# A change to a kernel

A Trainium2 kernel in raw Bass. Each change is traced through the code before it is run; then its result is given, and at the end why.

## The inputs

From the reference program:

~~~python
kernel_name = 'mk_adj_ffn_d2_adj_r2_6bbaa2'
~~~

The reference program's inputs, by name, type and shape:

~~~text
x: float32 [128, 128, 128]
adj: int32 [128, 128, 128]
L0_gnn_W: float32 [128, 128]
L0_gnn_a_1: float32 [128, 1]
L0_gnn_a_2: float32 [128, 1]
L0_gnn_a_12: float32 [128, 128]
L0_gnn_W_1: float32 [128, 128]
L0_gnn_W_2: float32 [128, 128]
L0_ffn_weight: float32 [128, 128]
L0_ffn_bias: float32 [128]
L1_gnn_W: float32 [128, 128]
L1_gnn_a: float32 [256, 1]
L1_ffn_Wr: float32 [128, 8]
L1_ffn_br: float32 [8]
L1_ffn_W1: float32 [8, 128, 256]
L1_ffn_b1: float32 [8, 256]
L1_ffn_W2: float32 [8, 256, 128]
L1_ffn_b2: float32 [8, 128]
L1_ffn_gamma: float32 [128]
L1_ffn_beta: float32 [128]
~~~

## The kernel

This version passes the check below. Parts that the changes do not touch are left out, as marked.

~~~python
from contextlib import ExitStack
import concourse.bass as bass
from concourse import mybir
F32 = mybir.dt.float32
BF16 = mybir.dt.bfloat16
I32 = mybir.dt.int32
ALU = mybir.AluOpType
ACT = mybir.ActivationFunctionType
AX = mybir.AxisListType
GRAPHS, P, D = 128, 128, 128
GRP = 4
W = GRP * D
NG = GRAPHS // GRP
UN = 4
# ... lines 15 to 23 left out
class Frames:
    def __init__(self, it, k, count, body):
        self.it, self.k, self.count, self.body = it, k, count, body
    def live(self, lag):
        return self.body or 0 <= self.it * UN + self.k - lag < self.count
    def group(self, lag=0):
        return self.it * UN + (self.k - lag)
    def pair(self, lag=0):
        return self.it * (UN // 2) + (self.k - lag) // 2
    def past(self, lag, n):
        return self.body or self.it * UN + self.k - lag >= n
    def slot(self, lag, n):
        return (self.k - lag) % n
def run_frames(eng, step, last_lag, history, ahead=0):
    first = -(-(last_lag + history) // UN)
    last = NG // UN - ahead
    assert first < last
    for t in range(first * UN):
        step(Frames(t // UN, t % UN, NG, False))
    with eng.Fori(first, last) as it:
        for k in range(UN):
            step(Frames(it, k, NG, True))
    for t in range(last * UN, NG + last_lag):
        step(Frames(t // UN, t % UN, NG, False))
# ... lines 48 to 55 left out
class Rstd:
    STEPS = 14
    def __init__(self, nc, m, done):
        self.nc, self.m, self.done = nc, m, done
    def step(self, n, pair, rstd, shift, stats=None):
        v, m, done = self.nc.vector, self.m, self.done
        stats = m.stats if stats is None else stats
        mean, squares = stats[:, :, 1], stats[:, :, 2]
        if n:
            v.wait_ge(done, pair * self.STEPS + n)
        if n == 0:
            i = v.tensor_scalar(m.var[:, :], squares, 1.0 / D, EPS, ALU.mult, ALU.add)
        elif n == 1:
            i = v.tensor_scalar(m.nhv[:, :], squares, -0.5 / D, -0.5 * EPS, ALU.mult, ALU.add)
        elif n == 2:
            i = v.tensor_scalar(m.seed[:, :], m.var[:, :].bitcast(I32), -0.5, RSQRT_SEED, ALU.mult, ALU.add)
        elif n < 12:
            y = [m.seed[:, :].bitcast(F32), m.ra[:, :], m.rb[:, :], rstd]
            a, b = y[n // 3 - 1], y[n // 3]
            if n % 3 == 0:
                i = v.tensor_tensor(m.rt[:, :], a, a, ALU.mult)
            elif n % 3 == 1:
                i = v.tensor_tensor(m.rt[:, :], m.rt[:, :], m.nhv[:, :], ALU.mult)
            else:
                i = v.scalar_tensor_tensor(b, m.rt[:, :], 1.5, a, ALU.add, ALU.mult)
        elif n == 12:
            i = v.tensor_tensor(m.rt[:, :], mean, rstd, ALU.mult)
        else:
            i = v.tensor_scalar(shift, m.rt[:, :], -1.0, 1.0, ALU.mult, ALU.add)
        i.then_inc(done, 1)
# ... lines 86 to 88 left out
def make_weights(nc, m, a):
    with ExitStack() as ctx:
        s_in = ctx.enter_context(nc.semaphore("w_in"))
        s_pe = ctx.enter_context(nc.semaphore("w_product"))
        s_dve = ctx.enter_context(nc.semaphore("w_copied"))
        block = ctx.enter_context(nc.Block())
# ... lines 95 to 131 left out
            pe.wait_ge(s_in, N_IN)
            pe.matmul(bank(0, D), raw[0], m.centre, start=True, stop=True)
            pe.transpose(bank(1, D), raw[3], m.ident)
            pe.transpose(bank(2, D), raw[4], m.ident)
            pe.matmul(bank(3, D), raw[5], m.centre, start=True, stop=True)
            pe.matmul(bk[:, 4, 0:2 * D], m.centre, m.w12_in, start=True, stop=True)
            pe.matmul(bank(5, D), m.centre, raw[5], start=True, stop=True)
            pe.matmul(bank(6, EXPERTS), m.centre, wr_in, start=True, stop=True).then_inc(s_pe, 1)
            pe.wait_ge(s_dve, 1)
            pe.matmul(bank(0, D), a12T, wcT, start=True, stop=True)
            pe.matmul(bank(1, D), m.centre, wfT, start=True, stop=False)
            pe.matmul(bank(1, D), m.one_row[:, 0:D], m.bias_less[:, :], start=False, stop=True)
            pe.matmul(bank(2, D), wc1T, asb, start=True, stop=True)
            pe.matmul(bank(3, D), wc1T, adb, start=True, stop=True).then_inc(s_pe, 1)
            pe.wait_ge(s_dve, 2)
            pe.matmul(bank(0, D), wcT, b_s, start=True, stop=False)
            pe.matmul(bank(0, D), a1b, wcT, start=False, stop=True).then_inc(s_pe, 1)
        @block.vector
        def _(v):
            chain = m.small
            n = [0]
            def after(i):
                n[0] += 1
                i.then_inc(chain, 1)
                v.wait_ge(chain, n[0])
            v.wait_ge(s_in, N_IN)
            after(v.memset(zero, 0.0))
            for to, j, scale in ((a1b, 0, 1.0 / D), (a2b, 1, 1.0 / D), (asb, 2, -1.0), (adb, 3, -1.0)):
                after(v.tensor_scalar(to, zero, vecs[:, j:j + 1], scale, ALU.add, ALU.mult))
            after(v.tensor_scalar(m.bias_less[:, :], bias_row, 1.0, None, ALU.subtract))
            after(v.memset(m.xv[:, :, :, 2 * D:], 1.0))
            after(v.memset(m.ones[:, :], 1.0))
            v.wait_ge(s_pe, 1)
            after(v.tensor_copy(wcT, bank(0, D)))
            after(v.tensor_copy(a12T, bank(1, D)))
            after(v.tensor_copy(wfT, bank(2, D)))
            after(v.tensor_copy(wc1T, bank(3, D)))
            after(v.tensor_copy(m.w12[:, :], bk[:, 4, 0:2 * D]))
            after(v.tensor_copy(m.wc[:, :], bank(5, D)))
            after(v.tensor_scalar(m.wr[:, :], bank(6, EXPERTS), 1.0 / P, None, ALU.mult))
            v.sem_inc(s_dve, 1)
            v.wait_ge(s_pe, 2)
            after(v.tensor_tensor(b_s, bank(0, D), a2b, ALU.add))
            after(v.tensor_copy(m.wf[:, :], bank(1, D)))
            after(v.tensor_copy(m.src_w[:, :], bank(2, D)))
            after(v.tensor_copy(m.dst_w[:, :], bank(3, D)))
            v.sem_inc(s_dve, 1)
            v.wait_ge(s_pe, 3)
            after(v.tensor_scalar(m.m_w[:, :], bank(0, D), -1.0, None, ALU.mult))
def two_statistics(v, stats, x, first, u, j, done):
    v.bn_stats(stats[:, GRP * u + j:GRP * u + j + 2, :].rearrange("p a b -> p (a b)"),
               x[:, bass.ds(first + j * D, 2 * D)].rearrange("p (g d) -> p d g", g=2)).then_inc(done, 1)
def statistics(v, stats, x, first, u, done):
    for j in range(0, GRP, 2):
        two_statistics(v, stats, x, first, u, j, done)
def transpose_graphs(pe, to, of, ident, done):
    for j in range(GRP):
        i = pe.transpose(to[:, j * D:(j + 1) * D], of[:, j * D:(j + 1) * D], ident)
    i.then_inc(done, 1)
def make_z(pool, m, s, z, rstd, shift, z_mul, z_ready, before=None):
    zq = by_graph(z)
    pool.tensor_tensor(zq, by_graph(grp(m.X, s)), each(rstd), ALU.mult).then_inc(z_mul, 1)
    pool.wait_ge(z_mul, (s if before is None else before) + 1)
    pool.tensor_tensor(zq, zq, each(shift), ALU.add).then_inc(z_ready, 1)
def softmax_rows(act, m, q, done, sums=None):
    for j in range(GRP):
        i = act.activation(m.p_s[:, q, j * D:(j + 1) * D], m.l_s[:, q, j * D:(j + 1) * D], ACT.Exp,
                           bias=m.nmax[:, q, j:j + 1], scale=-1.0,
                           accum_out=None if sums is None else sums[:, q, j:j + 1])
    i.then_inc(done, 1)
CHAIN = (0, 1, 2, 3), (4, 5, 6, 7), (8, 9, 10), (11, 12, 13)
def of_group(t, s):
    return t[:, bass.ds(s * GRP, GRP)]
def statistics_of(v, m, s, j, done):
    v.bn_stats(m.all_stats[:, bass.ds(s * GRP + j, 2), :].rearrange("p a b -> p (a b)"),
               m.X[:, bass.ds(s * W + j * D, 2 * D)].rearrange("p (g d) -> p d g", g=2)).then_inc(done, 1)
def rstd_of_body(v, m, rstd, done, f, ns):
    b = f.it - 1
    for n in ns:
        if n == 0 and f.past(4, UN):
# ... lines 212 to 217 stand in the diff
            return ctx.enter_context(nc.semaphore("a_" + name))
        adj_in = [sem(f"adj_in{i}") for i in range(4)]
        mask_kept = [sem(f"mask_kept{i}") for i in range(4)]
        masked, stats_done, rstd_done = sem("masked"), sem("stats_done"), sem("rstd_done")
        z_mul, z_ready = sem("z_mul"), sem("z_ready")
        t_done, zT_copied = sem("t_done"), sem("zT_copied")
        u_done, uT_copied = sem("u_done"), sem("uT_copied")
        xv_done, xv_copied = sem("xv_done"), sem("xv_copied")
        s_done, s_read = sem("s_done"), sem("s_read")
        max_ready, l_ready = sem("max_ready"), sem("l_ready")
        p_ready = sem("p_ready")
        pt_done, pT_copied = sem("pt_done"), sem("pT_copied")
        o_done, rden_done, h_done = sem("o_done"), sem("rden_done"), sem("h_done")
# ... lines 231 to 236 stand in the diff
        @block.sync
        def _(sp):
            def step(f):
                if f.live(0) and f.past(0, 4):
                    s, k = f.group(), f.slot(0, 4)
                    sp.wait_ge(stats_done, 2 * (s - 3))
                    load_group(sp, m, a, s, k)
                if f.live(8):
                    s, k = f.group(8), f.slot(8, 4)
                    if f.past(8, 4):
                        sp.wait_ge(masked, s - 3)
                    sp.dma_start(by_graph(m.adj_in[:, k, :]),
                                 a["adj"][bass.ds(s * GRP, GRP), :, :].rearrange("g n d -> n g d")).then_inc(adj_in[k], 16)
                if f.live(12):
                    s, k = f.group(12), f.slot(12, 4)
                    sp.wait_ge(masked, s + 1)
                    sp.dma_start(grp(m.MASK, s), m.mask[:, k, :]).then_inc(mask_kept[k], 16)
            run_frames(sp, step, 12, 4)
            sp.dma_start(m.w2x[:, :, :, :], a["L1_ffn_W2"].rearrange("e (c p) d -> p e c d", p=P))\
              .then_inc(m.experts_in, 16)
            sp.wait_ge(m.experts_in, 48)
            for k in range(4):
                sp.wait_ge(mask_kept[k], 16 * (NG // 4))
        @block.gpsimd
        def _(pool):
            def step(f):
                s, q = f.group(), f.slot(0, 2)
                pool.wait_ge(rstd_done, (f.it + 1) * Rstd.STEPS)
                if f.past(0, 2):
                    pool.wait_ge(t_done, s - 1)
                make_z(pool, m, s, m.z[:, q, :], of_group(m.rstd3, s), of_group(m.shift3, s), z_mul, z_ready)
            run_frames(pool, step, 0, 2)
        @block.tensor
        def _(pe):
            def step(f):
                if f.live(0):
                    s, q = f.group(), f.slot(0, 2)
                    pe.wait_ge(z_ready, s + 1)
                    if f.past(0, 1):
                        pe.wait_ge(zT_copied, s)
                    transpose_graphs(pe, bk[:, T_B, :], m.z[:, q, :], m.ident, t_done)
                if f.live(3):
                    s, q = f.group(3), f.slot(3, 2)
                    pe.wait_ge(p_ready, s + 1)
                    if f.past(3, 1):
                        pe.wait_ge(pT_copied, s)
                    transpose_graphs(pe, bk[:, PT_B, :], m.p_s[:, q, :], m.ident, pt_done)
                if f.live(1):
                    s, q = f.group(1), f.slot(1, 2)
                    pe.wait_ge(zT_copied, s + 1)
                    if f.past(1, 1):
                        pe.wait_ge(uT_copied, s)
                    pe.matmul(bk[:, U_B, :], m.m_w[:, :], m.zT[:, q, :], start=True, stop=True).then_inc(u_done, 1)
                    if f.past(1, 1):
                        pe.wait_ge(xv_copied, s)
                    for j in range(GRP):
                        i = pe.matmul(bk[:, XV_B + j // 2, (j % 2) * 2 * D:(j % 2 + 1) * 2 * D],
                                      m.zT[:, q, j * D:(j + 1) * D], m.w12[:, :], start=True, stop=True)
                    i.then_inc(xv_done, 1)
                if f.live(1):
                    s, q = f.group(1), f.slot(1, 2)
                    pe.wait_ge(uT_copied, s + 1)
                    if f.past(1, 1):
                        pe.wait_ge(s_read, GRP * s)
                    for j in range(GRP):
                        c = slice(j * D, (j + 1) * D)
                        i = pe.matmul(bk[:, S_B, c], m.uT[:, q, c], m.zT[:, q, c], start=True, stop=True)
                    i.then_inc(s_done, 1)
                if f.live(3):
                    s, q, k = f.group(3), f.slot(3, 2), f.slot(3, 4)
                    pe.wait_ge(pT_copied, s + 1)
                    if f.past(3, 1):
                        pe.wait_ge(h_done, s)
                    for j in range(GRP):
                        i = pe.matmul(bk[:, O_B + j // 2, (j % 2) * (D + 1):(j % 2 + 1) * (D + 1)],
                                      m.pT[:, q, j * D:(j + 1) * D], m.xv[:, k, j, D:], start=True, stop=True)
                    i.then_inc(o_done, 1)
            pe.wait_ge(m.experts_in, 32)
            for e in range(EXPERTS):
                pe.matmul(bk[:, e, 0:FF], m.centre, m.w1x[:, e, :], start=True, stop=True).then_inc(w1_done, 1)
# ... lines 317 to 319 left out
        def _(act):
            def step(f):
# ... lines 322 to 352 left out
                if f.live(4):
                    s, q = f.group(4), f.slot(4, 2)
                    act.wait_ge(h_done, s + 1)
                    if f.past(4, 2):
                        act.wait_ge(x_done, s - 1)
                    act.activation(m.e_s[:, q, :], m.h_s[:, q, :], ACT.Exp).then_inc(e_done, 1)
            run_frames(act, step, 4, 4)
        @block.vector
        def _(v):
            def step(f):
                def chain(*ns):
                    if f.live(4):
                        rstd_of_body(v, m, rstd, rstd_done, f, ns)
                def measure(j):
                    if f.live(0):
                        if j == 0:
                            v.wait_ge(m.x_in[f.k], 16 * (f.it + 1))
                            hold(v, m)
                        statistics_of(v, m, f.group(), j, stats_done)
                if not f.body and f.it * UN + f.k < EXPERTS:
                    e = f.it * UN + f.k
                    v.wait_ge(w1_done, e + 1)
                    v.scalar_tensor_tensor(m.w1x[:, e, :], m.b1[:, e * FF:(e + 1) * FF], 1.0 / P, bk[:, e, 0:FF],
                                           ALU.mult, ALU.add).then_inc(w1_copied, 1)
                ns = CHAIN[f.k]
                if f.k == 0 and f.live(4):
                    v.wait_ge(stats_done, 2 * UN * f.it)
                if f.live(11):
                    s, q, k = f.group(11), f.slot(11, 2), f.slot(11, 4)
                    v.wait_ge(s_done, s + 1)
                    v.wait_ge(masked, s + 1)
                    if f.past(11, 2):
                        v.wait_ge(l_ready, s - 1)
                    hold(v, m)
                    for j in range(GRP):
                        c = slice(j * D, (j + 1) * D)
                        v.tensor_tensor_reduce(m.t_s[:, q, c], bk[:, S_B, c], m.mask[:, k, c], 1.0, 3.0e38,
                                               ALU.add, ALU.min, m.nmin[:, q, j:j + 1]).then_inc(s_read, 1)
                        chain(*ns[j:j + 1])
                    v.wait_ge(s_read, GRP * (s + 1))
                    if f.past(11, 2):
                        v.wait_ge(p_ready, s - 1)
                    v.scalar_tensor_tensor(m.nmax[:, q, :], m.nmin[:, q, :], SLOPE, m.nmin[:, q, :], ALU.mult, ALU.min)\
                     .then_inc(max_ready, 1)
                    v.scalar_tensor_tensor(m.l_s[:, q, :], m.t_s[:, q, :], SLOPE, m.t_s[:, q, :], ALU.mult, ALU.min)\
                     .then_inc(l_ready, 1)
                else:
                    chain(*ns)
                if f.live(8):
                    s, k = f.group(8), f.slot(8, 4)
                    v.wait_ge(adj_in[k], 16 * (f.it - 1))
                    if f.past(8, 4):
                        v.wait_ge(mask_kept[k], 16 * (f.it - 2))
                        v.wait_ge(s_read, GRP * (s - 3))
                    v.tensor_scalar(m.mask[:, k, :], m.adj_in[:, k, :], 0, MASKED, ALU.is_le, ALU.mult)\
                     .then_inc(masked, 1)
                measure(0)
                if f.live(13):
                    s, q, k = f.group(13), f.slot(13, 2), f.slot(13, 4)
                    v.wait_ge(o_done, s + 1)
                    if f.past(13, 1):
                        v.wait_ge(h_done, s)
                    v.reciprocal(m.rden[:, q, :].rearrange("p (b j) -> p b j", b=2),
                                 bk[:, O_B:O_B + 2, D:2 * (D + 1):D + 1]).then_inc(rden_done, 1)
                    measure(2)
                    v.wait_ge(rden_done, s + 1)
                    if f.past(13, 2):
                        v.wait_ge(x_done, s - 1)
                    for j in range(GRP):
                        o = (j % 2) * (D + 1)
                        i = v.scalar_tensor_tensor(m.h_s[:, q, j * D:(j + 1) * D], bk[:, O_B + j // 2, o:o + D],
                                                   m.rden[:, q, j:j + 1], m.xv[:, k, j, 0:D], ALU.mult, ALU.add)
                    i.then_inc(h_done, 1)
                else:
                    measure(2)
                if f.live(14):
                    s, q = f.group(14), f.slot(14, 2)
                    v.wait_ge(e_done, s + 1)
                    v.scalar_tensor_tensor(m.e_s[:, q, :], m.e_s[:, q, :], 1.0, grp(m.X, s), ALU.min, ALU.add)\
                     .then_inc(ex_done, 1)
# ... lines 433 to 444 stand in the diff
        rstd = Rstd(nc, m.four, rstd_done)
        bk = m.banks
        z, zT = m.z_lin, m.zT_lin
        T_B, Y_B = 0, 2
        LAG = 12
        block = ctx.enter_context(nc.Block())
        @block.gpsimd
        def _(pool):
            def step(f):
                if f.k == UN - 1:
                    s = f.group()
                    pool.wait_ge(rstd_done, (f.it + 1) * Rstd.STEPS)
                    if f.past(0, 4):
                        pool.wait_ge(t_done, s - 3)
                    make_z(pool, m, s, z[:, f.k, :], of_group(m.rstd3, s), of_group(m.shift3, s), z_mul, z_pool_ready, f.it)
            run_frames(pool, step, 0, 4)
        @block.tensor
        def _(pe):
            def step(f):
                if f.live(0):
                    s, q, k = f.group(), f.slot(0, 2), f.slot(0, 4)
                    if f.k == UN - 1:
                        pe.wait_ge(z_pool_ready, f.it + 1)
                    else:
                        pe.wait_ge(z_act_ready, (UN - 1) * f.it + f.k + 1)
                    if f.past(0, 2):
                        pe.wait_ge(zT_copied, s - 1)
                    transpose_graphs(pe, bk[:, T_B + q, :], z[:, k, :], m.ident, t_done)
                if f.live(1):
                    s, k = f.group(1), f.slot(1, 4)
                    pe.wait_ge(zT_copied, s + 1)
                    if f.past(1, 4):
                        pe.wait_ge(x_done, s - 3)
                    for j in range(GRP):
                        c = slice(j * D, (j + 1) * D)
                        i = pe.matmul(bk[:, Y_B + k, c], zT[k][:, c], m.wf[:, :], start=True, stop=True)
                    i.then_inc(y_done, 1)
            run_frames(pe, step, 1, 4)
        @block.scalar
        def _(act):
            def step(f):
                if f.k < UN - 1 and f.live(0):
                    s, k = f.group(), f.slot(0, 4)
                    act.wait_ge(rstd_done, (f.it + 1) * Rstd.STEPS)
                    if f.past(0, 4):
                        act.wait_ge(t_done, s - 3)
                    for j in range(GRP):
                        n = s * GRP + j
                        i = act.activation(z[:, k, j * D:(j + 1) * D], m.X[:, bass.ds(s * W + j * D, D)], ACT.Identity,
                                           bias=m.shift3[:, bass.ds(n, 1)], scale=m.rstd3[:, bass.ds(n, 1)])
                    i.then_inc(z_act_ready, 1)
                if f.live(1):
                    s, q, k = f.group(1), f.slot(1, 2), f.slot(1, 4)
                    act.wait_ge(t_done, s + 1)
                    if f.past(1, 4):
                        act.wait_ge(y_done, s - 3)
                    act.copy(zT[k], bk[:, T_B + q, :]).then_inc(zT_copied, 1)
            run_frames(act, step, 1, 4)
        @block.vector
# ... lines 504 to 510 stand in the diff
                        s, k = f.group(LAG), f.slot(LAG, 4)
                        if half == 0:
                            v.wait_ge(y_done, s + 1)
                        x = m.X[:, bass.ds(s * W + half * 2 * D, 2 * D)]
                        i = v.tensor_tensor(x, x, bk[:, Y_B + k, half * 2 * D:(half + 1) * 2 * D], ALU.add)
# ... lines 516 to 530 stand in the diff
            run_frames(v, step, LAG, 4)
def layer1(nc, m):
    with ExitStack() as ctx:
        def sem(name):
            return ctx.enter_context(nc.semaphore("b_" + name))
        mask_in = [sem(f"mask_in{i}") for i in range(4)]
        x_copied = [sem(f"x_copied{i}") for i in range(4)]
        stats_done, rstd_done = sem("stats_done"), sem("rstd_done")
        stats3_done, rstd3_done = sem("stats3_done"), sem("rstd3_done")
        z_mul, z_ready = sem("z_mul"), sem("z_ready")
        t_done, zT_copied = sem("t_done"), sem("zT_copied")
        wh_done, wh_copied = sem("wh_done"), sem("wh_copied")
        s_done, s_read = sem("s_done"), sem("s_read")
        max_ready, l_ready = sem("max_ready"), sem("l_ready")
        p_ready = sem("p_ready")
        pt_done, pT_copied = sem("pt_done"), sem("pT_copied")
        o_done, rden_done, h_done = sem("o_done"), sem("rden_done"), sem("h_done")
        x_done, mean_done = sem("x_done"), sem("mean_done")
        mean_copied = sem("mean_copied")
        rstd = Rstd(nc, m, rstd_done)
        rstd3 = Rstd(nc, m.for_rstd3, rstd3_done)
        bk = m.banks
        T_B, PT_B, WH_B, S_B, MEAN_B, O_B = 0, 1, 2, 3, 5, 6
        block = ctx.enter_context(nc.Block())
        @block.sync
        def _(sp):
            def step(f):
                if f.live(0):
                    s, k = f.group(), f.slot(0, 4)
                    if f.past(0, 4):
                        sp.wait_ge(s_read, GRP * (s - 3))
                    sp.dma_start(m.mask[:, k, :], grp(m.MASK, s)).then_inc(mask_in[k], 16)
                if f.live(8):
                    s, k = f.group(8), f.slot(8, 4)
                    sp.wait_ge(x_done, s + 1)
                    hold(sp, m)
                    if f.past(8, 4):
                        sp.wait_ge(mean_done, s - 3)
                    sp.dma_start(m.x_copy[:, k, :], grp(m.X, s)).then_inc(x_copied[k], 16)
            run_frames(sp, step, 8, 4)
        @block.gpsimd
        def _(pool):
            def step(f):
                s, q = f.group(), f.slot(0, 2)
                p, r = f.pair(f.k % 2), (f.k // 2) % 2
                pool.wait_ge(rstd_done, (p + 1) * Rstd.STEPS)
                if f.past(0, 2):
                    pool.wait_ge(t_done, s - 1)
                half = slice(GRP * (f.k % 2), GRP * (f.k % 2) + GRP)
                make_z(pool, m, s, m.z[:, q, :], m.rstd[:, r, half], m.shift[:, r, half], z_mul, z_ready)
            run_frames(pool, step, 0, 2)
        @block.tensor
        def _(pe):
            def step(f):
                if f.live(0):
                    s, q = f.group(), f.slot(0, 2)
                    pe.wait_ge(z_ready, s + 1)
                    if f.past(0, 1):
                        pe.wait_ge(zT_copied, s)
                    transpose_graphs(pe, bk[:, T_B, :], m.z[:, q, :], m.ident, t_done)
                if f.live(3):
                    s, q = f.group(3), f.slot(3, 2)
                    pe.wait_ge(p_ready, s + 1)
                    if f.past(3, 1):
                        pe.wait_ge(pT_copied, s)
                    transpose_graphs(pe, bk[:, PT_B, :], m.p_s[:, q, :], m.ident, pt_done)
                if f.live(1):
                    s, q = f.group(1), f.slot(1, 2)
                    pe.wait_ge(zT_copied, s + 1)
                    if f.past(1, 2):
                        pe.wait_ge(s_read, GRP * (s - 1))
                    pe.matmul(bk[:, S_B + q, :], m.dst_w[:, :], m.zT[:, q, :], start=True, stop=False)
                    for j in range(GRP):
                        c = slice(j * D, (j + 1) * D)
                        i = pe.matmul(bk[:, S_B + q, c], m.zT[:, q, c], m.src_w[:, :], start=False, stop=j == GRP - 1)
                    i.then_inc(s_done, 1)
                    if f.past(1, 1):
                        pe.wait_ge(wh_copied, s)
                    for j in range(GRP):
                        c = slice(j * D, (j + 1) * D)
# ... lines 611 to 622 left out
                if f.live(8):
                    s, k = f.group(8), f.slot(8, 4)
                    pe.wait_ge(x_copied[k], 16 * (f.it - 1))
                    pe.wait_ge(rstd3_done, (f.pair(8 + f.k % 2) + 1) * Rstd.STEPS)
# ... lines 627 to 632 left out
        def _(act):
            def step(f):
# ... lines 635 to 640 left out
                if f.live(4):
# ... lines 642 to 644 left out
                    if f.past(4, 2):
                        act.wait_ge(x_done, s - 1)
# ... lines 647 to 673 left out
        def _(v):
            def step(f):
                def chain(*ns):
                    if f.live(f.k % 2):
                        r = (f.k // 2) % 2
                        for n in ns:
                            rstd.step(n, f.pair(f.k % 2), m.rstd[:, r, :], m.shift[:, r, :])
# ... lines 681 to 686 left out
                if f.k % 2 == 0 and f.live(0):
                    p = f.pair()
                    if f.past(0, 2):
                        v.wait_ge(rstd_done, p * Rstd.STEPS)
                    statistics(v, m.stats, m.X, f.group() * W, 0, stats_done)
                    statistics(v, m.stats, m.X, f.group() * W + W, 1, stats_done)
                    if f.past(0, 4):
                        v.wait_ge(z_ready, 2 * p - 2)
                    v.wait_ge(stats_done, 4 * (p + 1))
# ... lines 696 to 701 left out
                if f.k % 2 == 0 and f.live(10):
                    p = f.pair(10)
                    if f.past(10, 2):
                        v.wait_ge(rstd3_done, p * Rstd.STEPS)
                    v.wait_ge(x_done, 2 * (p + 1))
# ... lines 707 to 713 left out
                if f.live(5):
# ... lines 715 to 718 left out
                    v.wait_ge(mask_in[k], 16 * (f.it - (f.k == 0)))
# ... lines 720 to 738 left out
                if f.live(8):
                    s, q = f.group(8), f.slot(8, 2)
                    v.wait_ge(h_done, s + 1)
                    v.tensor_tensor(grp(m.X, s), grp(m.X, s), m.h_s[:, q, :], ALU.add).then_inc(x_done, 1)
# ... lines 743 to 745 left out
            v.wait_ge(mean_done, NG)
            v.tensor_copy(m.node_sums[:, :], bk[:, MEAN_B, 0:GRAPHS]).then_inc(mean_copied, 1)
            v.wait_ge(mean_copied, 1)
def route(nc, m):
    with ExitStack() as ctx:
        s_pe = ctx.enter_context(nc.semaphore("r_product"))
        s_v = ctx.enter_context(nc.semaphore("r_vector"))
        s_act = ctx.enter_context(nc.semaphore("r_exp"))
        kept = ctx.enter_context(nc.semaphore("r_kept"))
        back = ctx.enter_context(nc.semaphore("r_back"))
        block = ctx.enter_context(nc.Block())
# ... lines 757 to 852 left out
def experts(nc, m, out):
    with ExitStack() as ctx:
        def sem(name):
            return ctx.enter_context(nc.semaphore("e_" + name))
# ... lines 857 to 859 left out
        z_mul, z_ready, r_ready, xb_ready = sem("z_mul"), sem("z_ready"), sem("r_ready"), sem("xb_ready")
# ... lines 861 to 863 left out
        stats_done, rstd_done = sem("stats_done"), sem("rstd_done")
        f_ready, fg_mul, out_ready = sem("f_ready"), sem("fg_mul"), sem("out_ready")
        rstd = Rstd(nc, m, rstd_done)
# ... lines 867 to 871 left out
        block = ctx.enter_context(nc.Block())
        @block.sync
        def _(sp):
# ... lines 875 to 894 left out
            for k in range(4):
                sp.wait_ge(stored[k], 16 * (NG // 4))
        @block.gpsimd
        def _(pool):
            def step(f):
                if f.live(0):
# ... lines 901 to 904 left out
                    make_z(pool, m, s, m.z[:, q, :], m.rstd3[:, bass.ds(s * GRP, GRP)], m.shift3[:, bass.ds(s * GRP, GRP)],
                           z_mul, z_ready)
                    pool.wait_ge(z_ready, s + 1)
                    pool.wait_ge(b2_in[q], 16 * (2 * f.it + f.k // 2 + 1))
# ... lines 909 to 920 left out
        def _(pe):
            def hidden(f, j):
                s, q = f.group(1), f.slot(1, 2)
                if j == 0:
                    pe.wait_ge(zT_copied, s + 1)
                    pe.wait_ge(w1_in[q], 16 * GRP * (2 * f.it + (f.k - 1) // 2 + 1))
# ... lines 927 to 946 left out
            def step(f):
# ... lines 948 to 956 left out
                if f.live(0):
                    s, q = f.group(), f.slot(0, 2)
                    pe.wait_ge(z_ready, s + 1)
# ... lines 960 to 967 left out
        def _(act):
            def step(f):
                def normalise(j):
                    if f.live(5):
                        s, k = f.group(5), f.slot(5, 4)
                        p, r, odd = f.pair(6 - f.k % 2), k // 2, k % 2
                        if j == 0:
                            act.wait_ge(rstd_done, (p + 1) * Rstd.STEPS)
# ... lines 976 to 978 left out
                        act.activation(m.f_s[:, k, c], m.o_s[:, k, c], ACT.Identity,
                                       bias=m.shift[:, r, GRP * odd + j:GRP * odd + j + 1],
                                       scale=m.rstd[:, r, GRP * odd + j:GRP * odd + j + 1]).then_inc(f_ready, 1)
# ... lines 982 to 1003 left out
        def _(v):
# ... lines 1005 to 1012 left out
            def step(f):
                def chain(*ns):
                    lag = 2 + f.k % 2
                    if f.live(lag):
                        r = ((f.k - lag) // 2) % 2
                        for n in ns:
                            rstd.step(n, f.pair(lag), m.rstd[:, r, :], m.shift[:, r, :])
                if f.live(-1):
                    first_experts(f.group(-1), f.slot(-1, 2), f.past(-1, 2))
                if f.k % 2 == 0 and f.live(2):
                    p = f.pair(2)
                    if f.past(2, 2):
                        v.wait_ge(rstd_done, p * Rstd.STEPS)
                    v.wait_ge(y_used, 2 * GRP * (p + 1))
                    hold(v, m)
                    for u in range(2):
                        statistics(v, m.stats, m.o_s[:, f.slot(2 - u, 4), :], 0, u, stats_done)
                    v.wait_ge(stats_done, 4 * (p + 1))
# ... lines 1031 to 1060 left out
                if f.live(6):
# ... lines 1062 to 1066 left out
                    chain(first + 6)
                    v.wait_ge(fg_mul, s + 1)
                    if f.past(6, 4):
                        v.wait_ge(stored[k], 16 * (f.it - 1 - (f.k < 2)))
                    v.tensor_tensor(m.out_s[:, k, :], m.f_s[:, q, :], m.xb_s[:, k, :], ALU.add)\
                     .then_inc(out_ready, 1)
                else:
                    chain(first + 6)
            first_experts(0, 0, False)
            run_frames(v, step, 6, 4, ahead=1)
def kernel_program(nc, a, out):
    with ExitStack() as ctx:
        def sb(name, shape, dt=F32):
            return ctx.enter_context(nc.sbuf_tensor("sb_" + name, shape, dt))
        m = Memory()
        m.X = sb("X", [P, GRAPHS * D])
        m.MASK = sb("MASK", [P, GRAPHS * D], BF16)
        m.adj_in = sb("adj_in", [P, 4, W], I32)
        m.mask = sb("mask", [P, 4, W], BF16)
        m.z, m.zT, m.uT = (sb(name, [P, 2, W]) for name in ("z", "zT", "uT"))
        m.t_s = sb("t_s", [P, 2, W])
        m.l_s = sb("l_s", [P, 2, W])
        m.p_s = sb("p_s", [P, 2, W])
        m.pT = sb("pT", [P, 2, W])
        m.h_s, m.e_s = (sb(name, [P, 2, W]) for name in ("h_s", "e_s"))
        m.xv = sb("xv", [P, 4, GRP, 2 * D + 1])
        m.stats = sb("stats", [P, 8, 3])
        m.var, m.nhv, m.ra, m.rb, m.rt = (sb(name, [P, 8]) for name in ("var", "nhv", "ra", "rb", "rt"))
        m.seed = sb("seed", [P, 8], I32)
        m.rstd = sb("rstd", [P, 2, 8])
        m.shift = sb("shift", [P, 2, 8])
        m.rstd3 = sb("rstd3", [P, GRAPHS])
        m.shift3 = sb("shift3", [P, GRAPHS])
        m.nmin, m.nmax, m.sums, m.rden = (sb(name, [P, 2, GRP]) for name in ("nmin", "nmax", "sums", "rden"))
        m.consts = sb("consts", [P, 2 * D + EXPERTS])
        m.ident, m.centre, m.iota = m.consts[:, 0:D], m.consts[:, D:2 * D], m.consts[:, 2 * D:]
        m.ones = sb("ones", [P, D])
        m.one_row = sb("one_row", [1, 2 * D])
        m.m_w = sb("m_w", [P, D])
        m.wf, m.wc = sb("wf", [P, D]), sb("wc", [P, D])
        m.src_w, m.dst_w = sb("src_w", [P, D]), sb("dst_w", [P, D])
        m.gamma, m.beta = sb("gamma", [P, D]), sb("beta", [P, D])
        m.w12 = sb("w12", [P, 2 * D])
        m.wr = sb("wr", [P, EXPERTS])
        m.br_row = sb("br_row", [1, EXPERTS])
        m.bias_less = sb("bias_less", [1, D])
        m.b2_rows = sb("b2_rows", [EXPERTS, D])
        m.w1x = sb("w1x", [P, EXPERTS, FF])
        m.w2x = sb("w2x", [P, EXPERTS, FF // P, D])
        floats = m.MASK[:, :].bitcast(F32)
        m.raw = [floats[:, i * D:(i + 1) * D] for i in range(6)]
        m.w12_in = floats[:, D:3 * D]
        m.banks = ctx.enter_context(nc.psum_tensor("banks", [P, 8, W], F32))
        m.node_sums = sb("node_sums", [P, GRAPHS])
        m.x_copy = sb("x_copy", [P, 4, W])
        m.b1 = m.x_copy[:, :, :].rearrange("p q n -> p (q n)")
        m.for_rstd3 = Memory()
        m3 = m.for_rstd3
        m3.var, m3.nhv, m3.ra, m3.rb, m3.rt = (sb(name + "3", [P, 8]) for name in ("var", "nhv", "ra", "rb", "rt"))
        m3.stats, m3.seed = sb("stats3", [P, 8, 3]), sb("seed3", [P, 8], I32)
        m.held = {eng: ctx.enter_context(nc.semaphore(f"held{i}")) for i, eng in enumerate((nc.vector, nc.sync))}
        m.shift_beta = sb("shift_beta", [P, D])
        m.expert = sb("expert", [1, GRAPHS * TOPK], I32)
        m.weight = sb("weight", [P, GRAPHS * TOPK])
        m.d_expert = nc.dram_tensor("d_expert", (GRAPHS, TOPK), I32, kind="Internal").ap()
        m.d_weight = nc.dram_tensor("d_weight", (GRAPHS, TOPK), F32, kind="Internal").ap()
        m.d_b2 = nc.dram_tensor("d_b2", (GRAPHS, D), F32, kind="Internal").ap()
        m.z_lin = m.adj_in[:, :, :].bitcast(F32)
        m.zT_lin = [t[:, q, :] for t in (m.zT, m.pT) for q in range(2)]
        m.w1_top = floats[:, 0:2 * GRP * TOPK * FF].rearrange("p (q n f) -> p q n f", q=2, n=GRP * TOPK)
        m.g_s, m.b2_all = m.uT, m.e_s
        m.y_s = m.t_s[:, 0, :].rearrange("p (j d) -> p j d", j=GRP)
        m.o_s = floats[:, 2 * GRP * TOPK * FF:2 * GRP * TOPK * FF + 4 * W].rearrange("p (k w) -> p k w", k=4)
        xv = m.xv[:, :, :, :].rearrange("p a g n -> p (a g n)")
        m.r_s, m.f_s = (xv[:, i * 4 * W:(i + 1) * 4 * W].rearrange("p (k w) -> p k w", k=4) for i in range(2))
        m.xb_s = m.x_copy
        m.out_s = m.adj_in[:, :, :].bitcast(F32)
        m.four = Memory()
        m4 = m.four
        m4.var, m4.nhv, m4.ra, m4.rb, m4.rt = (sb(name + "4", [P, UN * GRP]) for name in ("var", "nhv", "ra", "rb", "rt"))
# ... lines 1147 to 1152 stand in the diff
        layer0(nc, m, a)
        linear(nc, m)
        layer1(nc, m)
        route(nc, m)
        experts(nc, m, out)
def kernel(**inputs):
    import numpy as np
    import concourse.bacc as bacc
    from concourse.bass_utils import run_bass_kernel_spmd
    arrays = {name: np.ascontiguousarray(v) for name, v in inputs.items()}
    arrays["consts"] = np.concatenate([np.eye(D), np.eye(D) - 1 / D, np.tile(np.arange(EXPERTS), (P, 1))], 1)\
        .astype(np.float32)
    arrays["one_row"] = np.concatenate([np.full((1, D), 1 / D), np.ones((1, D))], 1).astype(np.float32)
    nc = bacc.Bacc("TRN2", target_bir_lowering=False, num_devices=1)
    a = {name: nc.dram_tensor(f"in_{name}", v.shape, mybir.dt.from_np(v.dtype), kind="ExternalInput").ap()
         for name, v in arrays.items()}
    out = nc.dram_tensor("out_x", (GRAPHS, P, D), F32, kind="ExternalOutput").ap()
    kernel_program(nc, a, out)
    r = run_bass_kernel_spmd(nc, [{f"in_{name}": v for name, v in arrays.items()}], core_ids=[0])
    return r.results[0]["out_x"]
~~~

## The check

Each version is built for the chip and then run in the instruction-level simulator with its race detector on. The run must end, and the outputs must be finite and agree with the reference within bounds. A version can fail by a data race, a semaphore race, a deadlock, NaN or inf, wrong values, a read of memory that it has not written, or a refusal by the build. The simulator fills memory that was never written with NaN and refuses most reads of bytes that still belong to an earlier tile.

## Change 1, to the kernel above

~~~diff
--- before.py
+++ after.py
@@ -212,6 +212,15 @@
             v.wait_ge(done, b * Rstd.STEPS)
         here = bass.ds(b * (UN * GRP), UN * GRP)
         rstd.step(n, b, m.rstd3[:, here], m.shift3[:, here], m.all_stats[:, here, :])
+EARLY = 2 * UN
+def early_statistics(v, m, rstd, t):
+    f = Frames(t // UN, t % UN, NG, False)
+    if t == UN:
+        v.wait_ge(m.f_stats_done, 2 * UN)
+    if f.live(UN):
+        rstd_of_body(v, m, rstd, m.f_rstd_done, f, CHAIN[f.k])
+    for j in range(0, GRP, 2):
+        statistics_of(v, m, t, j, m.f_stats_done)
 def layer0(nc, m, a):
     with ExitStack() as ctx:
         def sem(name):
@@ -231,6 +240,7 @@
         e_done, ex_done, x_done = sem("e_done"), sem("ex_done"), sem("x_done")
         w1_done, w1_copied = sem("w1_done"), sem("w1_copied")
         rstd = Rstd(nc, m.four, rstd_done)
+        linear_rstd = Rstd(nc, m.four, m.f_rstd_done)
         bk = m.banks
         T_B, PT_B, U_B, S_B, XV_B, O_B = 0, 1, 2, 3, 4, 6
         block = ctx.enter_context(nc.Block())
@@ -433,12 +443,20 @@
                     v.wait_ge(ex_done, s + 1)
                     v.scalar_tensor_tensor(grp(m.X, s), m.h_s[:, q, :], 0.0, m.e_s[:, q, :], ALU.max, ALU.add)\
                      .then_inc(x_done, 1)
+                t = 0 if f.body else f.it * UN + f.k - NG
+                if not f.body and 0 <= t < EARLY:
+                    if t == 0:
+                        v.wait_ge(z_ready, EARLY)
+                    if t == UN:
+                        v.wait_ge(rstd_done, NG // UN * Rstd.STEPS)
+                    v.wait_ge(x_done, EARLY)
+                    early_statistics(v, m, linear_rstd, t)
             run_frames(v, step, 14, 2)
 def linear(nc, m):
     with ExitStack() as ctx:
         def sem(name):
             return ctx.enter_context(nc.semaphore("f_" + name))
-        stats_done, rstd_done = sem("stats_done"), sem("rstd_done")
+        stats_done, rstd_done = m.f_stats_done, m.f_rstd_done
         z_act_ready, z_mul, z_pool_ready = sem("z_act_ready"), sem("z_mul"), sem("z_pool_ready")
         t_done, zT_copied = sem("t_done"), sem("zT_copied")
         y_done, x_done = sem("y_done"), sem("x_done")
@@ -504,7 +522,7 @@
         def _(v):
             def step(f):
                 def chain(*ns):
-                    if f.live(4):
+                    if f.live(4) and f.past(0, EARLY):
                         rstd_of_body(v, m, rstd, rstd_done, f, ns)
                 def add(half):
                     if f.live(LAG):
@@ -516,15 +534,15 @@
                         if half:
                             i.then_inc(x_done, 1)
                 ns = CHAIN[f.k]
-                if f.k == 0 and f.live(4):
+                if f.k == 0 and f.live(4) and f.past(0, EARLY):
                     v.wait_ge(stats_done, 2 * UN * f.it)
                 chain(ns[0])
-                if f.live(0):
+                if f.live(0) and f.past(0, EARLY):
                     statistics_of(v, m, f.group(), 0, stats_done)
                 chain(ns[1])
                 add(0)
                 chain(ns[2])
-                if f.live(0):
+                if f.live(0) and f.past(0, EARLY):
                     statistics_of(v, m, f.group(), 2, stats_done)
                 chain(*ns[3:])
                 add(1)
@@ -1147,6 +1165,8 @@
         m4.seed = sb("seed4", [P, UN * GRP], I32)
         m.all_stats = sb("all_stats", [P, GRAPHS, 3])
         m.small = ctx.enter_context(nc.semaphore("small"))
+        m.f_stats_done, m.f_rstd_done = (ctx.enter_context(nc.semaphore("f_" + name))
+                                         for name in ("stats_done", "rstd_done"))
         m.experts_in = ctx.enter_context(nc.semaphore("experts_in"))
         m.x_in = [ctx.enter_context(nc.semaphore(f"x_in{i}")) for i in range(4)]
         make_weights(nc, m, a)
~~~

### Trace

**Step 1. The diff, hunk by hunk.**
- Hunk 1 adds `EARLY = 8` and `early_statistics`, which touches `m.all_stats`, `m.X`, `m.rstd3`, `m.shift3`, `m.f_stats_done` and `m.f_rstd_done`.
- Hunk 2 adds `linear_rstd`, on the temporaries `m.four` with `m.f_rstd_done`.
- Hunk 3 adds a block to the end of layer0's vector `step`, with waits on `z_ready`, `rstd_done` and `x_done`.
- Hunk 3 also replaces, in `linear`, two local semaphores by the `m.` ones.
- Hunks 4 and 5 guard linear's chain, its wait and both statistics calls with `f.past(0, EARLY)`.
- Hunk 6 allocates the two semaphores in `kernel_program`.

**Step 2. When the new block runs.** `run_frames(v, step, 14, 2)` gives first = ceil(16/4) = 4 and last = 8. The static frames are 0..15 and 32..45, and the loop covers 16..31. In the loop `f.body` is true, so no register value enters `t`. In frames 0..15, `t` runs from -32 to -17 and is excluded. Frames 32..39 give t = 0..7, and frames 40..45 give 8..13, also excluded. The block runs exactly eight times.

**Step 3. Is X final when measured?** At t = 0 the frame is 32, and layer0 has just issued the X write of group 18. The block waits `v.wait_ge(x_done, EARLY)`. `x_done` is incremented by the vector engine once per group in order, so 8 covers groups 0..7, the only ones that `statistics_of(v, m, t, j, ...)` reads. Later layer0 writes go to groups 19..31. Linear first changes group 0 of X at frame 12. The early values therefore equal what linear would have measured.

**Step 4. Overwriting `all_stats`.** t = 0 writes entries 0..3, and t = 7 ends at entry 31. Old readers are layer0's bodies 0 and 1, at steps 0, 1 and 12. At frame 32 the chain is live (32 - 4 = 28) and works on b = 7. Its step 0 has `v.wait_ge(done, b * Rstd.STEPS)` = 98, so bodies 0..6 have completed before the early write is issued. Body 7 reads entries 112..127, which are disjoint. The Trainium skill's VectorE page says that DRAIN is no data fence; here this wait supplies a completed increment.

**Step 5. Could the early chain overwrite `rstd3` under GpSimd?** Step 11 writes `rstd3[:, 0:16]` and step 13 writes `shift3[:, 0:16]`, both at t = 7. The printed readers on GpSimd are `make_z` for groups 0..3. The multiply reads rstd and increments `z_mul`; the add waits on that, reads shift and increments `z_ready`. At t = 0 the vector waits `z_ready >= 8`, which covers groups 0..7. GpSimd can reach 8 without vector frame 32, because groups 0..7 need `rstd_done >= 28` and `t_done >= 6`, both supplied before that frame. Some of ACT's layer0 lines are left out; besides the vector's own step 12 of body 0, the printed code names no other reader of these rows in layer0.

**Step 6. The shared temporaries `m.four`.** Body 7 of layer0 uses them at frames 32..35. The early chain begins at t = 4, frame 36, and step 0 has no wait of its own, since `f.past(4, UN)` at t = 4 is 0 >= 4, false. The block supplies `v.wait_ge(rstd_done, NG // UN * Rstd.STEPS)` = 112. Layer0 makes 8 x 14 = 112 increments, the last at frame 35. The wait is reachable and covers every old read and write of var, nhv, seed, ra, rb and rt.

**Step 7. Early chain against early statistics.** t = 0..3 give two increments each, so `f_stats_done` can reach 8. At t = 4 the wait for 8 precedes step 0, which reads entries 0..15. Frames t = 4..7 run `CHAIN[0]`..`CHAIN[3]`, steps 0..13 with b = 0, and step n waits `f_rstd_done >= n`. Statistics at t = 4..7 write entries 16..31 and touch nothing that b = 0 reads. The totals are `f_stats_done` 16 and `f_rstd_done` 14.

**Step 8. Linear's first trips.** Here first = ceil((12 + 4)/4) = 4. Frames 0..7 skip chain and statistics. At frame 8, `wait_ge(stats_done, 2 * UN * f.it)` asks for 16, which is already present. Step 0 then has b = 1 and `f.past(4, UN)` true, so it waits 14, also present; that closes the reuse of `m.four` and makes body 0 complete. Step n waits 14 + n. Entries 16..31 come from early groups 4..7. Statistics at frame 8 measure group 8, bringing the count to 20 after frame 9. At frame 12 the wait is 24, equal to 16 + 4 x 2.

**Step 9. Middle and last trips.** In the body `past` is true, so frame 16 waits 32 statistics (groups 0..15) and 42 chain steps, both as before. Frame 32 waits 64, and the total is 16 + 24 x 2 = 64. Frames 32..35 run b = 7, ending at 14 + 7 x 14 = 112. GpSimd and ACT wait at most (7 + 1) x 14 = 112. No wait exceeds its supply.

**Step 10. Does starting earlier let linear's other engines collide or stall?** ACT and GpSimd may make z of groups 0..3 at once, since `f_rstd_done` is 14 on entry. X of a group is changed only after `y_done >= s + 1`, which follows the transpose and so the z reads. PE holds the Y banks with `x_done >= s - 3`, and z slots are held by `t_done >= s - 3`. Group 4's z needs 28 steps, produced in vector frames 8..11, before the first add at frame 12 needs `y_done >= 1`. There is no cycle. The statistics read of groups 0..7 completed by the 16-wait at frame 8, before the X write at frame 12.

**Step 11. Do the semaphores keep their counts between blocks?** They are entered on `kernel_program`'s context before `make_weights`, so leaving layer0 does not release them. Both stay in scope through linear. Linear no longer allocates "f_stats_done" or "f_rstd_done", so the names do not duplicate. Each has increments from the vector engine only. Values of body 0 cross from layer0's block to linear's, as X itself does: linear's ACT reads X with no wait on layer0's `x_done`. The lines of the block exit are not shown.

**Step 12. Operand rules and `hold`.** The `bn_stats` and Rstd operand forms are the same as linear's own, on SBUF, with integers in place of loop registers, as the static frames already pass. `hold` is not called by the early code; its body is left out, and linear's statistics do not call it either. Nothing printed makes it a data guard for these reads. No SBUF is added.

**Step 13. Weighing.** No fault was found. The riskiest new accesses are the early writes of `rstd3` and `shift3` against layer0's GpSimd reads, closed by `v.wait_ge(z_ready, EARLY)`, and the reuse of `m.four`, closed by the wait for 112. The remaining doubt is the unseen block boundary and `hold`. The forecast is that the version will pass.

Verdict before the run: it passes the check (chance of passing: 91 in 100).

### Result

The version passed the check.

## Why change 1 passed

A near version deadlocked:

~~~text
DeadlockException: Deadlock detected!
simulate(): machine quiescent with 21 timeline(s) still parked — deadlock:
  Core 0: DVE waits for an instruction of its own.
  The program has branches, so an instruction said to be still to come may never run.
  Core 0: DVE is stuck at I-1817 (EventSemaphore, just before kernel.py:206): a_rstd_done (Sem123) is 102 and must be >= 112. DVE I-1826 (TensorTensor, kernel.py:78) would add 1, but comes 7 instructions after this wait, on the same engine; 9 more instructions would add to it.
[cut]
~~~

From that version to this one:

~~~diff
--- before.py
+++ after.py
@@ -447,6 +447,7 @@
                 if not f.body and 0 <= t < EARLY:
                     if t == 0:
+                        v.wait_ge(z_ready, EARLY)
+                    if t == UN:
                         v.wait_ge(rstd_done, NG // UN * Rstd.STEPS)
-                        v.wait_ge(z_ready, 2 * EARLY)
                     v.wait_ge(x_done, EARLY)
                     early_statistics(v, m, linear_rstd, t)
~~~

The early block borrows layer0's vector queue, the `m.four` temporaries and the low columns of `rstd3` and `shift3`. It could most easily have broken at its wait for all of layer0's chain steps, 8 x 14 = 112. The vector engine makes those increments itself, the last in `CHAIN[3]` at frame 35. In the passing version the wait sits under `if t == UN:`, which is frame 36, just before the early chain first writes `m.four`.

The near version made the same wait at t = 0, frame 32. By then bodies 0..6 had given 98 and `CHAIN[0]` of body 7 four more, so `a_rstd_done` is 102. The message reports exactly this: 102, must be >= 112, with the next increment 7 instructions after the wait on DVE and 9 more to follow. 102 + 1 + 9 = 112, all behind the wait.

The deciding rule comes from the code and the message: an engine cannot pass a wait whose increments it issues later itself. Of these two waits the passing version keeps only `v.wait_ge(z_ready, EARLY)` at t = 0, well before the early chain first writes `rstd3` at t = 7. It covers GpSimd's reads of groups 0..3 and, of the chain steps, needs only `rstd_done` 28. The near version's `2 * EARLY` needs 56, also reachable by count. That wait alone was not run.

The trace in hindsight. Step 6 decided it: it placed the wait at frame 36, counted 112 increments with the last at frame 35, and called it reachable; the near version's 102 at frame 32 confirms that count. Step 5 rightly found `z_ready >= 8` reachable, although layer0's ACT lines are partly left out. Steps 11 and 12 left the block exit and the body of `hold` open. The pass settles both for the simulator, not for a chip.

To carry over. When work is put early into an engine's queue behind a wait on a semaphore that only the same engine increments, count the increments issued before that wait; it must not ask for more.
